# A change to a kernel

A Trainium2 kernel in raw Bass. Each change is traced through the code before it is run; then its result is given, and at the end why.

## The inputs

From the reference program:

~~~python
kernel_name = 'mk_gnn_ffn_d1_gnn_r8_c108a9'
~~~

The reference program's inputs, by name, type and shape:

~~~text
x: float32 [6250, 256]
src: int32 [206250]
dst: int32 [206250]
L0_gnn_W_heads: float32 [8, 64, 256]
L0_gnn_b_heads: float32 [8, 64]
L0_gnn_a_heads: float32 [8, 128]
L0_gnn_g_heads: float32 [8, 64]
L0_gnn_beta_heads: float32 [8, 64]
L0_gnn_W_out: float32 [256, 512]
L0_gnn_b_out: float32 [256]
L0_gnn_a_out: float32 [512]
L0_gnn_g_out: float32 [256]
L0_gnn_beta_out: float32 [256]
L0_ffn_router_w: float32 [8, 256]
L0_ffn_w1: float32 [8, 256, 256]
L0_ffn_b1: float32 [8, 256]
L0_ffn_w2: float32 [8, 256, 256]
L0_ffn_b2: float32 [8, 256]
~~~

## The kernel

This version passes the check below. Parts that the changes do not touch are left out, as marked.

~~~python
import concourse.bass as bass
from concourse import mybir
from contextlib import ExitStack
FP32 = mybir.dt.float32
BF16 = mybir.dt.bfloat16
FP16 = mybir.dt.float16
I32 = mybir.dt.int32
U16 = mybir.dt.uint16
U32 = mybir.dt.uint32
ALU = mybir.AluOpType
ACT = mybir.ActivationFunctionType
AX = mybir.AxisListType
P = 128
NODES = 6250
FEAT = 256
HEADS = 8
# ... lines 17 to 19 left out
EXPERTS = 8
LN_EPS = 1e-5
SLOPE = 0.2
NB = max(n for n in range(1, P + 1) if NODES % n == 0)
BLOCKS = NODES // NB
CHUNK_BLOCKS = 10
CHUNKS = BLOCKS // CHUNK_BLOCKS
assert CHUNKS * CHUNK_BLOCKS == BLOCKS and CHUNK_BLOCKS % 2 == 0 and BLOCKS % 2 == 0 and BLOCKS <= 64
# ... lines 28 to 30 left out
assert EVEN % 16 == 0 and EVEN < min(NB, EP)
PARTS = 6
PCOLS = ECOLS // PARTS
assert PARTS * PCOLS == ECOLS
PART_TILES = (EP * PCOLS + 2 * (P - 1) * BLOCKS) // P
GROUP = 4
HALVES = 2
MOST_TILES = (EDGES + P * BLOCKS) // P
LANE_GROUPS = 2
STEPS = -(-MOST_TILES // (GROUP * LANE_GROUPS)) * GROUP * LANE_GROUPS
COLS = -(-STEPS // P) * P
GROUPS = STEPS // GROUP
LANE_RING = 2
LANE_CHUNKS = GROUPS // LANE_GROUPS
assert LANE_CHUNKS * LANE_GROUPS == GROUPS
PIECES = 3
DST_LOW = 1024
DST_HIGHS = 8
DST_BITS = (DST_LOW * DST_HIGHS).bit_length() - 1
assert NODES <= DST_LOW * DST_HIGHS == 1 << DST_BITS and (NB + 1) * DST_HIGHS <= 1024
MAGIC = 1.5 * 2.0 ** 23
TILE_SHIFT = P.bit_length() - 1
assert 1 << TILE_SHIFT == P
SUM_BANKS = 4
assert SUM_BANKS & (SUM_BANKS - 1) == 0
NOWHERES = 2
ALONE = -(-3 * BLOCKS // GROUP)
# ... lines 58 to 63 stand in the diff
ROW2 = FEAT + 4
class Chain:
    def __init__(self, eng, sem, base=0):
        self.eng, self.sem, self.base, self.n = eng, sem, base, 0
    def mark(self, ins):
        ins.then_inc(self.sem, 1)
        self.n += 1
    def wait(self):
        self.eng.wait_ge(self.sem, self.base + self.n)
def column(ap, width):
    return ap.unsqueeze(2).to_broadcast([ap.shape[0], ap.shape[1], width])
def middle(ap, count):
    return ap.unsqueeze(1).to_broadcast([ap.shape[0], count, ap.shape[1]])
class Beside:
    def __init__(self, *works):
        self.works = [w for w in works if w is not None]
        self.due = [next(w, None) for w in self.works]
    def upto(self, step):
        while True:
            ready = [(d, n) for n, d in enumerate(self.due) if d is not None and (step is None or d <= step)]
# ... lines 84 to 87 left out
class Stage:
    def __init__(self, nc, ctx, sems, name):
        self.nc, self.ctx, self.sems, self.name = nc, ctx, sems, name
    def sb(self, name, shape, dt=FP32):
        return self.ctx.enter_context(self.nc.sbuf_tensor(f"{self.name}_{name}", shape, dt))
    def ps(self, name, shape, dt=FP32):
        return self.ctx.enter_context(self.nc.psum_tensor(f"{self.name}_{name}", shape, dt))
# ... lines 95 to 121 left out
def project_heads(nc, ctx, sems, k, x, w_heads, b_heads, a_heads, table1, s_src1, banks, spare):
    st = Stage(nc, ctx, sems, "proj")
    KF, OUT = FEAT // P, 2 * HEADS
    ROWS = 3
# ... lines 126 to 129 left out
    scale, bias = (st.sb(n, [NB, 2, CHUNK_BLOCKS]) for n in ("scale", "bias"))
    w_rows = st.sb("w_rows", [P, HD // P, FEAT])
    w_t = st.sb("w_t", [P, KF, HD])
    a_cols = st.sb("a_cols", [P, HD // P, OUT])
    wa = st.sb("wa", [P, KF, OUT])
    b_col = st.sb("b_col", [P, HD // P])
    b_wide = st.sb("b_wide", [P, HD // P, P])
    b_row = st.sb("b_row", [P, ROW1])
    b_src = st.sb("b_src", [P, HEADS])
    normed_t = st.sb("normed_t", [P, 2, KF, NB])
    rows = st.sb("rows", [P, ROWS, ROW1])
    wide_ps, small_ps, ps_t, ps_h, ps_s = banks
    turned_ps = ps_t[:, 0:KF * NB].rearrange("p (f n) -> p f n", n=NB)
    names = ("w_loaded b_loaded a_zeroed a_loaded vec var_ready std_ready is_scaled b_widened w_turned w_kept wa_made wa_kept "
             "is_normed turned turn_kept products scored rows_kept rows_made src_cleared")
    s = {n: st.sem(n) for n in names.split()}
    stored, x_loaded = [st.sem(f"stored{n}") for n in range(ROWS)], [st.sem(f"x_loaded{n}") for n in range(2)]
    def begins(b):
        return 60 + 18 * b
    def sync():
# ... lines 150 to 157 left out
        for b in range(BLOCKS):
            yield begins(b) + 34
            c = b // CHUNK_BLOCKS
            if b % CHUNK_BLOCKS == 0 and 1 <= c < CHUNKS - 1:
                sp.wait_ge(s["is_normed"], b)
                load(c + 1)
            sp.wait_ge(s["rows_made"], b + 1)
            for at in (slice(0, EVEN), slice(EVEN, NB)):
                sp.dma_start(table1[b * NB + at.start:b * NB + at.stop, :], rows[at, b % ROWS, :]).then_inc(stored[b % ROWS], 16)
        for n in range(ROWS):
            sp.wait_ge(stored[n], 32 * len(range(n, BLOCKS, ROWS)))
    def gpsimd():
# ... lines 170 to 176 left out
        for b in range(BLOCKS):
            yield begins(b) + 28
            pool.wait_ge(s["rows_kept"], b + 1)
            here = rows[0:NB, b % ROWS, :]
            pool.tensor_tensor(here, here, b_row[0:NB, :], ALU.add).then_inc(s["rows_made"], 1)
        pool.wait_ge(s["src_cleared"], 1)
        pool.tensor_tensor(s_src1[0:NB, :, :], s_src1[0:NB, :, :], middle(b_src[0:NB, :], BLOCKS), ALU.add)
    def vector():
# ... lines 185 to 188 left out
        for c in range(CHUNKS):
# ... lines 190 to 205 left out
            seq.mark(dve.reciprocal(scale[:, c % 2, :], within[:, :]))
            seq.wait()
            dve.scalar_tensor_tensor(bias[:, c % 2, :], mean[:, :], -0.5, scale[:, c % 2, :], ALU.mult, ALU.mult).then_inc(s["is_scaled"], 1)
    def scalar():
# ... lines 210 to 215 left out
        act.dma_start(b_row[:, 0:HD], flat_b.partition_broadcast(P)).then_inc(s["b_loaded"], 16)
# ... lines 217 to 219 left out
        for odd in range(PER_COLUMN):
            at = slice(odd * HDIM, (odd + 1) * HDIM)
            for side in range(2):
                first = side * HEADS + odd
                act.dma_start(flat_a[at, first:first + (HD // P - 1) * (OUT + PER_COLUMN) + 1:OUT + PER_COLUMN],
# ... lines 225 to 231 left out
        for f in range(KF):
            act.activation(wa[:, f, :], small_ps[:, f, 0:OUT], ACT.Copy)
        act.wait_ge(s["b_loaded"], 32)
        act.activation(b_src[:, :], ps_t[:, 0:HEADS], ACT.Copy)
        act.activation(b_row[:, HD:ROW1], ps_t[:, HEADS:OUT], ACT.Copy).then_inc(s["wa_kept"], 1)
        def steps():
            for c in range(CHUNKS):
                yield max(1, begins(c * CHUNK_BLOCKS) - 14), ("spread", c)
            for b in range(BLOCKS):
                yield begins(b), ("normal", b)
                yield begins(b) + 8, ("turn", b)
                yield begins(b) + 24, ("rows", b)
        for when, (what, n) in sorted(steps(), key=lambda one: one[0]):
            yield when
            if what == "spread":
                act.wait_ge(s["var_ready"], n + 1)
                act.activation(within[:, :], within[:, :], ACT.Sqrt, bias=k["eps"][0:NB, :], scale=1.0 / FEAT).then_inc(s["std_ready"], 1)
            elif what == "normal":
                c, at = n // CHUNK_BLOCKS, n % CHUNK_BLOCKS
                act.wait_ge(s["is_scaled"], c + 1)
                if n >= 2:
                    act.wait_ge(s["turned"], n - 1)
                act.activation(normed[0:NB, n % 2, :], x_raw[0:NB, c % 2, at, :], ACT.Identity, bias=bias[:, c % 2, at:at + 1],
                               scale=scale[:, c % 2, at:at + 1]).then_inc(s["is_normed"], 1)
            elif what == "turn":
                act.wait_ge(s["turned"], n + 1)
# ... lines 258 to 260 left out
            else:
# ... lines 262 to 264 left out
                if n >= ROWS:
                    act.wait_ge(stored[n % ROWS], 32 * (n // ROWS))
                act.activation(rows[0:NB, n % ROWS, 0:HD], ps_h[0:NB, :], ACT.Copy)
                act.activation(rows[0:NB, n % ROWS, HD:ROW1], ps_s[0:NB, HEADS:OUT], ACT.Copy)
                act.activation(s_src1[0:NB, n, :], ps_s[0:NB, 0:HEADS], ACT.Copy).then_inc(s["rows_kept"], 1)
    def tensor():
# ... lines 271 to 278 left out
        for f in range(KF):
            for q in range(HD // P):
                pe.matmul(small_ps[:, f, 0:OUT], w_rows[:, q, f * P:(f + 1) * P], a_cols[:, q, :], start=q == 0, stop=q == HD // P - 1)
        pe.wait_ge(s["b_widened"], 1)
        for q in range(HD // P):
            ins = pe.matmul(ps_t[:, 0:OUT], b_wide[:, q, :], a_cols[:, q, :], start=q == 0, stop=q == HD // P - 1)
# ... lines 285 to 291 left out
        for when, (what, n) in sorted(steps(), key=lambda one: one[0]):
            yield when
            if what == "turn":
                pe.wait_ge(s["is_normed"], n + 1)
# ... lines 296 to 301 left out
                ins.then_inc(s["turned"], 1)
            elif what == "product":
# ... lines 304 to 308 left out
                pe.matmul(ps_h[0:NB, :], normed_t[:, b % 2, f, :], w_t[:, f, :], start=f == 0, stop=f == KF - 1)
            else:
                for f in range(KF):
                    ins = pe.matmul(ps_s[0:NB, 0:OUT], normed_t[:, n % 2, f, :], wa[:, f, :], start=f == 0, stop=f == KF - 1)
                ins.then_inc(s["scored"], 1)
                kept["scored"] = n + 1
    kept = {"scored": 0, "w": s["w_kept"], "wa": s["wa_kept"], "rows": s["rows_kept"], "KF": KF,
            "stored": [(stored[n], 32 * len(range(n, BLOCKS, ROWS))) for n in range(ROWS)]}
    return {"sync": sync, "gpsimd": gpsimd, "vector": vector, "scalar": scalar, "tensor": tensor}, kept
PART_TIME, COPY_TIME = 164, 60
def ring_of(arena):
    return arena[:, :].rearrange("p (u j w) -> p u j w", u=HEADS_RING, j=GROUP)
# ... lines 321 to 327 left out
def sort_edges(nc, sems, k, src, dst, node_of, local_of, step_info, first_row, lane_rows, projection, arena, table, gathered):
    with ExitStack() as ctx:
# ... lines 330 to 338 left out
        left = arena[0:EP, 6 * ECOLS:HEADS_RING * GROUP * ROW1].bitcast(BF16)
# ... lines 340 to 346 left out
        before = st.sb("before", [P, P])
# ... lines 348 to 372 left out
        done = st.sb("done", [P, 1])
# ... lines 374 to 385 left out
        assert COLS <= 2048 and 64 * (DST_LOW - 1) < 65536
# ... lines 387 to 389 left out
        assert PCOLS % COLUMNS == 0 and COLUMNS % SLOTS == 0
# ... lines 391 to 396 left out
        assert END_AT <= 2 * (HEADS_RING * GROUP * ROW1 - 6 * ECOLS)
# ... lines 398 to 405 left out
        assert TURNS_OUT < SWEEPS and TB <= 4
        step_of = st.sb("step_of", [P, PARTS * TB])
        QUARTER = COLS // 4
        def later(row, rows, dt):
            at = member_all[:, row * 2 * COLS:(row + rows) * 2 * COLS]
            return at.bitcast(dt).rearrange("p (r s) -> p r s", r=rows)
        goes_to = later(0, 2, FP32)
        ROUTES = 7
        TURNED_AT = (0, COLS // P // 2 + 1, COLS // P)
        SPANS = [(at * P, to * P) for at, to in zip(TURNED_AT, TURNED_AT[1:])]
        WIDEST = max(to - at for at, to in SPANS)
        assert ROUTES * WIDEST <= 4 * COLS and WIDEST <= 1024 and ROUTES < PARTS * TB
        route = member_all[:, 0:ROUTES * WIDEST].bitcast(FP16).rearrange("p (u s) -> p u s", u=ROUTES)
        def spread_over(half):
            at, to = SPANS[half]
# ... lines 421 to 423 left out
        assert GROUP % NOWHERES == 0
# ... lines 425 to 427 left out
        block_row = st.sb("block_row", [1, STEPS + 2])
# ... lines 429 to 436 left out
        works, kept = projection(ctx, (ps_b, ps_c, ps_a[:, 1, :], ps_a[:, 0, :], ps_d[:, 1, :]),
# ... lines 438 to 452 left out
        def _(pool):
# ... lines 454 to 461 left out
            nc.gpsimd.memset(done[:, :], 0.0)
# ... lines 463 to 473 left out
            nc.gpsimd.affine_select(out=one_column[:, :], in_=one_column[:, :], compare_op=ALU.not_equal, fill=1.0,
                                    base=-P, pattern=[[1, 2 * P]], channel_multiplier=0)
            nc.gpsimd.affine_select(out=one_each[:, :], in_=one_each[:, :], compare_op=ALU.is_gt, fill=0.0,
                                    base=BLOCKS, pattern=[[0, 1]], channel_multiplier=-1)
            nc.gpsimd.affine_select(out=far[:, :], in_=far[:, :], compare_op=ALU.not_equal, fill=NOWHERE,
                                    base=-BLOCKS, pattern=[[0, 1]], channel_multiplier=1).then_inc(s["shaped"], 1)
            nc.gpsimd.tensor_tensor(row_at[:, :], k["ident"][:, 0:BLOCKS], k["ident"][:, 64:64 + BLOCKS], ALU.add).then_inc(s["laid_out"], 1)
            nc.gpsimd.memset(flat_place[:, ECOLS:], 0.0).then_inc(s["laid_out"], 1)
            pool.wait_ge(s["dst_used"], 1)
            nc.gpsimd.memset(flat_place[:, 0:ECOLS], 0.0).then_inc(s["laid_out"], 1)
            extra.upto(None)
            for part in range(PARTS):
                if part == 0:
                    pool.wait_ge(s["lane_known"], 1)
                for n in range(part * PCOLS, (part + 1) * PCOLS):
                    if n % SLOTS in SCALED:
                        made = scaled_before(n)
                        if made >= LANES_AHEAD:
                            pool.wait_ge(s["scaled"], made - LANES_AHEAD + 1)
# ... lines 493 to 503 stand in the diff
        def _(dve):
            seq = Chain(dve, s["vec"])
            dve.wait_ge(s["src_loaded"], 32)
            seq.mark(nc.vector.tensor_copy(low[:, :], src_i[:, :]))
            seq.wait()
            seq.mark(nc.vector.tensor_scalar(high[:, :], low[:, :], -(NB - 1) / 2.0, 1.0 / NB, ALU.add, ALU.mult))
            seq.wait()
            seq.mark(nc.vector.tensor_scalar(high[:, :], high[:, :], MAGIC, None, ALU.add))
            seq.wait()
            seq.mark(nc.vector.tensor_scalar(key[:, :], high[:, :], -MAGIC, None, ALU.add))
            seq.wait()
            def take_targets():
                dve.wait_ge(s["dst_loaded"], 32)
                seq.mark(nc.vector.tensor_scalar(scratch_i[:, :], dst_i[:, :], 10, None, ALU.logical_shift_right))
                nc.vector.tensor_scalar(src_i[:, :], dst_i[:, :], DST_LOW - 1, None, ALU.bitwise_and).then_inc(s["dst_used"], 1)
                dve.wait_ge(s["shaped"], 1)
                nc.vector.tensor_copy(before_b[:, :], before[0:EP, :]).then_inc(s["cast"], 1)
            def numbers():
                yield ranked_at(0, 9)
# ... lines 523 to 535 left out
            for part in range(PARTS):
# ... lines 537 to 546 left out
                seq.mark(nc.vector.tensor_copy(done_i[:, :], done[:, :]))
# ... lines 548 to 556 left out
                seq.mark(nc.vector.tensor_tensor(done[:, :], done[:, :], upto[:, PCOLS - 1:PCOLS], ALU.add))
# ... lines 558 to 589 left out
            seq.mark(nc.vector.tensor_scalar(count_i[:, :], done[:, :], float(P - 1), None, ALU.add))
# ... lines 591 to 654 left out
            blocks = block_row[:, 1:STEPS + 1]
# ... lines 656 to 661 left out
            def bank_numbers():
                dve.wait_ge(s["block_known"], 4)
                now, then = by_group(blocks), by_group(block_row[:, 2:STEPS + 2])
                first = (slice(0, ALONE), slice(0, GROUP))
                ends = (slice(ALONE, GROUPS), slice(GROUP - 1, GROUP))
                block_i = by_group(step_info[96:97, 0:STEPS])
                changed, spread = by_group(flags[:, 0, 0:STEPS]), by_group(flags[:, 1, 0:STEPS])
                before_i, after_i = by_group(turn_i[0:1, 0:STEPS]), by_group(turn_i[32:33, 0:STEPS])
                seq.mark(nc.vector.tensor_copy(step_info[96:97, 0:STEPS], blocks))
# ... lines 671 to 701 left out
                firsts, nexts = now[:, :, 0], by_group(block_row[:, 1 + GROUP:STEPS + 1])[:, :, 0]
# ... lines 703 to 713 left out
            def decode(half):
                at, to = SPANS[half]
# ... lines 716 to 726 left out
            for half, (at, to) in enumerate(SPANS):
# ... lines 728 to 739 left out
            decode(len(SPANS) - 1)
            dve.wait_ge(s["nodes_known"], len(SPANS))
            seq.wait()
        @block.scalar
        def _(act):
            nc.scalar.activation(block_row[:, :], k["iota"][0:1, 0:1].to_broadcast([1, STEPS + 2]), ACT.Copy, bias=-1.0)\
# ... lines 746 to 757 left out
            for q in range(4):
                of_step = (ps_c, ps_d)[q // 2][:, q % 2, 0:QUARTER]
                at, n = q * QUARTER, min(QUARTER, STEPS - q * QUARTER)
                nc.scalar.activation(step_info[0:1, at:at + n], of_step[32:33, 0:n], ACT.Copy)
                nc.scalar.activation(block_row[:, 1 + at:1 + at + n], of_step[0:1, 0:n], ACT.Copy, bias=-1.0).then_inc(s["block_known"], 1)
            def scale_columns(part, first, last):
                for n in range(part * PCOLS + first * COLUMNS, part * PCOLS + last * COLUMNS):
                    slot, value_at = n % SLOTS, slice(n, n + 1)
                    if slot in SCALED:
# ... lines 767 to 769 left out
                        nc.scalar.activation(by_lane[:, slot, 0, :], plain_lane[:, made % LANES_AHEAD, :], ACT.Copy, scale=low[:, value_at])
                        nc.scalar.activation(by_lane[:, slot, 1, :], plain_lane[:, made % LANES_AHEAD, :], ACT.Copy,
                                             scale=high[:, value_at]).then_inc(s["scaled"], 1)
            def take_sums(part):
# ... lines 774 to 776 left out
                nc.scalar.activation(packed[:, 0, :], ps_a[:, part % 2, 0:PART_TILES], ACT.Copy, scale=1.0 / 16)
                nc.scalar.activation(packed[:, 1, :], ps_b[:, part % 2, 0:PART_TILES], ACT.Copy, scale=64.0).then_inc(s["packed_made"], 1)
# ... lines 779 to 793 left out
            for half, turned in enumerate((ps_c, ps_d)):
                act.wait_ge(s["local_turned"], half + 1)
                for q in range(2):
                    at, to = TURNED_AT[half] + 4 * q, min(TURNED_AT[half] + 4 * (q + 1), TURNED_AT[half + 1])
                    nc.scalar.activation(lane_t[:, at:to, :], turned[:, q, 0:(to - at) * P].rearrange("p (n l) -> p n l", l=P), ACT.Copy)\
                        .then_inc(s["lane_kept"], 1)
        @block.tensor
        def _(pe):
# ... lines 802 to 806 left out
            for part in range(PARTS):
# ... lines 808 to 818 left out
                if kept["scored"]:
                    pe.wait_ge(kept["rows"], kept["scored"])
# ... lines 821 to 825 left out
                else:
                    pe.wait_ge(s["cast"], 1)
                    pe.wait_ge(s["row_ready"], 2)
                    pe.wait_ge(kept["w"], kept["KF"])
                    pe.wait_ge(kept["wa"], 1)
# ... lines 831 to 842 left out
            pe.wait_ge(kept["rows"], BLOCKS)
# ... lines 844 to 912 left out
            for half in range(len(SPANS)):
                for n in range(PARTS * TB):
                    turn, w = half * PARTS * TB + n, min(P, PART_TILES - n % TB * P)
                    pe.wait_ge(s["route_made"], turn + 1)
                    each = (SPANS[half][1] - SPANS[half][0]) // 2
# ... lines 918 to 923 left out
            for half in range(len(SPANS)):
# ... lines 925 to 927 left out
def done_by(rank):
    return STEPS if rank == BLOCKS - 1 else MOST_TILES * (rank + 1) // BLOCKS
AHEAD = 2
LATE = 8
ADDED_LATE = 3
LATE_OUT = LATE + 2 * GROUP
EACH_TURN = {"zeroed": 1, "split": 4, "is_split": 1, "hot_made": GROUPS, "turn_made": GROUPS, "scored": GROUPS, "reduced": GROUPS,
             "added": GROUPS, "leaky": GROUPS, "is_weight": GROUPS, "brought": GROUPS, "ready": STEPS, "summed": STEPS, "taken": takes_by(STEPS)}
def aggregate_heads(nc, sems, k, s, gathered, lanes_in, table, s_src, node_of, local_of, step_info, lane_rows, sums_of, beside, arena):
    with ExitStack() as ctx:
        st = Stage(nc, ctx, sems, "heads")
        row, width, heads = ROW1, HD, HEADS
        RING = HEADS_RING
        HOTS = 3
        TURNS = 3
# ... lines 943 to 945 left out
        rows = ring_of(arena)
# ... lines 947 to 955 left out
        banks = st.ps("banks", [P, SUM_BANKS * 512])
        ps_s = st.ps("ps_s", [P, 512])
        ps_k = st.ps("ps_k", [P, 512])
        near = ps_k[:, 0:2 * GROUP * heads].rearrange("p (u j h) -> p u j h", u=2, h=heads)
        iota = ps_k[:, 512 - P:512]
        EACH = PIECES * heads
        SCORES_BEHIND = 1
        works = beside(ctx, s["taken"], s["is_split"])
        block = st.block()
        @block.sync
        def _(sp):
            extra = Beside(*(work() for work in works["sync"]))
            for n in range(LANE_CHUNKS):
                extra.upto((n - LANE_RING - 1) * LANE_GROUPS * GROUP)
                if n >= LANE_RING:
                    sp.wait_ge(s["turn_made"], (n - LANE_RING + 1) * LANE_GROUPS)
                first, count = n * LANE_GROUPS * GROUP, LANE_GROUPS * GROUP
                sp.dma_start(lanes[:, n % LANE_RING, :],
                             lane_rows[first:first + count, :].rearrange("s l -> (s l)").partition_broadcast(P))\
                    .then_inc(lanes_in[n % LANE_RING], 16)
# ... lines 976 to 984 stand in the diff
            _, (bank, place) = nc.values_load_multi_w_load_instructions(
                step_info[32:33, g * 2 * GROUP + GROUP - 1:g * 2 * GROUP + GROUP + 1], engines=(engine,), min_val=0,
                max_val=SUM_BANKS * 512, skip_runtime_bounds_check_because="the sort writes them within bounds")
            return (nc.s_assert_within(bank, 0, (SUM_BANKS - 1) * 512, skip_runtime_bounds_check_because="a bank"),
                    nc.s_assert_within(place, 0, BLOCKS + NOWHERES - 1, skip_runtime_bounds_check_because="a block or none"))
        def flush_info(g, engine):
            _, found = nc.values_load_multi_w_load_instructions(
                step_info[32:33, g * 2 * GROUP:(g + 1) * 2 * GROUP], engines=(engine,), min_val=0,
                max_val=SUM_BANKS * 512, skip_runtime_bounds_check_because="the sort writes them within bounds")
            bank = [nc.s_assert_within(v, 0, (SUM_BANKS - 1) * 512, skip_runtime_bounds_check_because="a bank") for v in found[0:GROUP]]
            place = [nc.s_assert_within(v, 0, BLOCKS + NOWHERES - 1, skip_runtime_bounds_check_because="a block or none")
                     for v in found[GROUP:2 * GROUP]]
            return bank + place
        @block.vector
        def _(dve):
            seq = Chain(dve, s["split"])
            extra = Beside(*(work() for work in works["vector"]))
            def make_turn(g):
                n, part = g // LANE_GROUPS, g % LANE_GROUPS
                dve.wait_ge(lanes_in[n % LANE_RING], 16 * (n // LANE_RING + 1))
# ... lines 1005 to 1020 left out
            def add_target(g):
                dve.wait_ge(gathered[g % RING], (g // RING + 1) * 16 * GROUP)
                dve.wait_ge(s["reduced"], g + 1)
                nc.vector.tensor_tensor(score[:, g % 3, :, :], score[:, g % 3, :, :],
                                        rows[:, g % RING, :, width:width + heads], ALU.add).then_inc(s["added"], 1)
# ... lines 1026 to 1029 left out
            def weigh(g, j):
                by_head = rows[:, g % RING, j, 0:width].rearrange("p (h d) -> p h d", h=heads)
# ... lines 1032 to 1077 left out
        def _(act):
            def make_weight(g):
                act.wait_ge(s["leaky"], g + 1)
                nc.scalar.activation(weight[:, g % 3, :, :], score[:, g % 3, :, :], ACT.Exp, scale=-1.0)\
                    .then_inc(s["is_weight"], 1)
            extra = Beside(*(work() for work in works["scalar"]))
# ... lines 1084 to 1111 left out
        def _(pe):
# ... lines 1113 to 1139 left out
            extra = Beside(*(work() for work in works["tensor"]))
            for g in range(SCORE_AHEAD):
                source_scores(g)
            for g in range(GROUPS):
# ... lines 1144 to 1151 left out
                for j in range(GROUP):
# ... lines 1153 to 1159 left out
                    nc.tensor.matmul(banks[:, bass.ds(info[j], width)], hot[:, g % HOTS, j, :], rows[:, g % RING, j, 0:width],
# ... lines 1161 to 1165 left out
def aggregate_out(nc, sems, k, s, gathered, lanes_in, table, s_src, node_of, local_of, step_info, lane_rows, sums_of, beside, loads):
    with ExitStack() as ctx:
        st = Stage(nc, ctx, sems, "out")
        RING, HOTS, TURNS, BANKS = OUT_RING, 6, 10, 3
        BATCH, LEAD = 4, 6
        BATCHES = GROUPS // BATCH
        assert BATCHES * BATCH == GROUPS
        TURN_AHEAD = LEAD + BATCH
        rows = st.sb("rows", [P, RING, GROUP, ROW2])
# ... lines 1175 to 1186 left out
        gathered_base = [16 * GROUP * len(range(u, GROUPS, HEADS_RING)) if u < HEADS_RING else 0 for u in range(RING)]
# ... lines 1188 to 1197 left out
        def _(sp):
            extra = Beside(*(work() for work in works["sync"]))
# ... lines 1200 to 1213 left out
        def _(pool):
            for g in range(GROUPS):
                for j in range(GROUP):
                    step = g * GROUP + j
                    if g >= RING and j % HALVES == 0:
                        pool.wait_ge(s["summed"], base["summed"] + (g - RING) * GROUP + j + HALVES)
                    nc.gpsimd.indirect_dma_start(
                        out=rows[:, g % RING, j, :], out_offset=None, in_=table[:, :],
                        in_offset=bass.IndirectOffsetOnAxis(ap=node_of[:, step:step + 1], axis=0)).then_inc(gathered[g % RING], 16)
        @block.vector
        def _(dve):
            seq = Chain(dve, s["split"], base["split"])
            extra = Beside(*(work() for work in works["vector"]))
# ... lines 1227 to 1240 left out
            def add_target(g):
                dve.wait_ge(gathered[g % RING], gathered_base[g % RING] + (g // RING + 1) * 16 * GROUP)
                dve.wait_ge(s["reduced"], base["reduced"] + g // BATCH + 1)
                nc.vector.tensor_tensor(score[:, g % 3, :], picked[:, g // BATCH % 2, g % BATCH * GROUP:(g % BATCH + 1) * GROUP],
                                        rows[:, g % RING, :, FEAT], ALU.add).then_inc(s["added"], 1)
# ... lines 1246 to 1281 left out
            for g in range(GROUPS + 2):
# ... lines 1283 to 1294 left out
                if ADDED_LATE <= g * HALVES < STEPS // HALVES + ADDED_LATE:
# ... lines 1296 to 1306 left out
                if ADDED_LATE <= g * HALVES + 1 < STEPS // HALVES + ADDED_LATE:
# ... lines 1308 to 1311 left out
        def _(act):
            def make_weight(g):
                act.wait_ge(s["leaky"], base["leaky"] + g + 1)
                nc.scalar.activation(weight[:, g % 3, :], score[:, g % 3, :], ACT.Exp, scale=-1.0).then_inc(s["is_weight"], 1)
            extra = Beside(*(work() for work in works["scalar"]))
# ... lines 1317 to 1326 left out
        def _(pe):
# ... lines 1328 to 1337 left out
                ins.then_inc(s["scored"], 1)
            extra = Beside(*(work() for work in works["tensor"]))
            pe.wait_ge(s["is_split"], base["is_split"] + 1)
            for batch in range(LEAD // BATCH + 1):
                source_scores(batch)
            for g in range(GROUPS):
                for j in range(GROUP):
                    step, run = g * GROUP + j, (g * GROUP + j) // HALVES
                    if step % HALVES == 0 and run >= BANKS:
                        pe.wait_ge(s["taken"], base["taken"] + (run - BANKS + 1) * HALVES)
                    pe.wait_ge(s["ready"], base["ready"] + step + 1)
                    nc.tensor.matmul(banks[:, run % BANKS, step % HALVES, :], hot[:, g % HOTS, j, :], rows[:, g % RING, j, 0:FEAT],
                                     start=True, stop=True).then_inc(s["summed"], 1)
                    if j == 0 and (g + LEAD) % BATCH == 0 and g + LEAD < GROUPS:
                        source_scores((g + LEAD) // BATCH)
                    extra.upto(step)
            extra.upto(None)
def project_out(nc, ctx, sems, k, taken, src_split, s_src1, sums1, g_heads, beta_heads, w_out, b_out, a_out, first_row, table2, s_src2):
    st = Stage(nc, ctx, sems, "mid")
    OUT = FEAT + 2
# ... lines 1358 to 1365 stand in the diff
    g_col, beta_col = st.sb("g_col", [P, KQ]), st.sb("beta_col", [P, KQ])
    b_row = s_src1[:, :, :].rearrange("p b h -> p (b h)")[:, 0:OUT]
    rows = st.sb("rows", [P, ROW2])
    b_wide, ones = rows[:, 0:RQ * P].rearrange("p (r o) -> p r o", o=P), rows[:, 0:P]
    stats = st.sb("stats", [NB, HEADS, 6])
    mean, apart, within = (st.sb(n, [NB, HEADS]) for n in ("mean", "apart", "within"))
    root, newton, scale, bias = (st.sb(n, [NB, HEADS]) for n in ("root", "newton", "scale", "bias"))
    ps_t, ps_h = st.ps("ps_t", [P, 512]), st.ps("ps_h", [P, 512])
    ps_u = ps_t
    by_q = ps_t[:, 0:FRONT].rearrange("p (q n) -> p q n", n=NB)
    names = ("w_loaded b_loaded g_loaded widened ones_made w_turned w_kept wa_made wa_kept row_made row_known vec act_seq "
             "var_ready is_root scaled is_normed turned is_power is_elu products rows_made stored")
    s = {n: st.sem(n) for n in names.split()}
    def sync():
        sp = nc.sync
        yield 0
        sp.dma_start(work[:, :, :], w_out.rearrange("(q p) f -> p q f", p=P)).then_inc(s["w_loaded"], 16)
        for side in range(2):
            part = a_out[(1 - side) * FEAT:(2 - side) * FEAT]
            sp.dma_start(a_cols[:, :, side], part.rearrange("(q p) -> p q", p=P), allow_slow_non_contiguous=True)\
# ... lines 1386 to 1389 left out
        sp.dma_start(b_row[:, 0:FEAT], b_out.partition_broadcast(P)).then_inc(s["b_loaded"], 16)
        for to, part in ((g_col, g_heads), (beta_col, beta_heads)):
            sp.dma_start(to[:, :], part.rearrange("h d -> (h d)").rearrange("(q p) -> p q", p=P), allow_slow_non_contiguous=True)\
                .then_inc(s["g_loaded"], 16)
        for rank in range(BLOCKS):
            yield done_by(rank) + LATE + 32
            sp.wait_ge(s["rows_made"], rank + 1)
# ... lines 1397 to 1399 left out
            for at in (slice(0, EVEN), slice(EVEN, NB)):
                sp.dma_start(table2[bass.ds(first + at.start, at.stop - at.start), :], rows[at, :]).then_inc(s["stored"], 16)
        yield STEPS + LATE + 44
        sp.wait_ge(s["stored"], 32 * BLOCKS)
    def vector():
        dve, seq = nc.vector, Chain(nc.vector, s["vec"])
        yield 4
        dve.memset(s_src2[:, :], 0.0).then_inc(s["widened"], 1)
        yield 12
        dve.wait_ge(s["b_loaded"], 32)
        dve.tensor_copy(b_wide[:, :, :], column(b_col[:, :], P)).then_inc(s["widened"], 1)
        yield 21
        dve.wait_ge(s["wa_made"], 1)
        dve.memset(ones, 1.0).then_inc(s["ones_made"], 1)
        yield 28
        dve.wait_ge(s["row_made"], 1)
        seq.mark(dve.tensor_tensor(b_row[:, 0:FEAT], b_row[:, 0:FEAT], ps_h[:, 0:FEAT], ALU.subtract))
        seq.mark(dve.tensor_copy(b_row[:, FEAT:OUT], ps_u[:, 2 * KQ:2 * KQ + 2]))
        seq.wait()
        seq.mark(dve.memset(rows[:, FEAT + 1:ROW2], 0.0))
# ... lines 1420 to 1425 stand in the diff
            dve.wait_ge(taken, takes_by(done_by(rank)))
            for h in range(HEADS):
                seq.mark(dve.bn_stats(stats[:, h, :], sums1[0:NB, rank * HD + h * HDIM:rank * HD + (h + 1) * HDIM]))
            seq.wait()
            yield done + 4
            seq.mark(dve.tensor_tensor(mean[:, :], stats[:, :, 1], stats[:, :, 4], ALU.add))
            seq.mark(dve.tensor_tensor(apart[:, :], stats[:, :, 1], stats[:, :, 4], ALU.subtract))
            seq.mark(dve.tensor_tensor(within[:, :], stats[:, :, 2], stats[:, :, 5], ALU.add))
            seq.wait()
            seq.mark(dve.tensor_tensor(apart[:, :], apart[:, :], apart[:, :], ALU.mult))
            seq.mark(dve.tensor_scalar(mean[:, :], mean[:, :], 0.5, None, ALU.mult))
            seq.wait()
            dve.scalar_tensor_tensor(within[:, :], apart[:, :], HDIM / 4.0, within[:, :], ALU.mult, ALU.add)\
                .then_inc(s["var_ready"], 1)
            yield done + 10
            dve.wait_ge(s["is_root"], rank + 1)
            dve.wait_ge(s["var_ready"], rank + 1)
            seq.mark(dve.tensor_tensor(newton[:, :], root[:, :], root[:, :], ALU.mult))
            seq.wait()
            seq.mark(dve.scalar_tensor_tensor(newton[:, :], within[:, :], HDIM * LN_EPS, newton[:, :], ALU.add, ALU.mult))
            seq.wait()
            seq.mark(dve.tensor_scalar(newton[:, :], newton[:, :], -0.5 / HDIM, 1.5, ALU.mult, ALU.add))
            seq.wait()
            if rank:
                dve.wait_ge(s["is_normed"], SHARES * rank)
            seq.mark(dve.tensor_tensor(scale[:, :], root[:, :], newton[:, :], ALU.mult))
# ... lines 1452 to 1466 stand in the diff
        act.wait_ge(s["w_turned"], 1)
        act.activation(w_t[:, 0:2, 0:FEAT], ps_t[:, :].rearrange("p (q o) -> p q o", o=FEAT), ACT.Copy).then_inc(s["w_kept"], 1)
        yield 15
        act.activation(w_t[:, 2:4, 0:FEAT], ps_h[:, :].rearrange("p (q o) -> p q o", o=FEAT), ACT.Copy).then_inc(s["w_kept"], 1)
        yield 20
        act.wait_ge(s["wa_made"], 1)
        act.activation(w_t[:, :, FEAT:OUT], ps_u[:, 0:2 * KQ].rearrange("p (q o) -> p q o", o=2), ACT.Copy).then_inc(s["wa_kept"], 1)
        act.wait_ge(s["g_loaded"], 32)
        for rank in range(BLOCKS):
            done = done_by(rank) + LATE
            yield done + 5
            act.wait_ge(s["var_ready"], rank + 1)
            if rank:
                act.wait_ge(s["scaled"], rank)
            seq.mark(act.activation(root[:, :], within[:, :], ACT.Ln, bias=k["eps"][0:NB, :], scale=1.0 / HDIM))
            seq.wait()
            act.activation(root[:, :], root[:, :], ACT.Exp, scale=-0.5).then_inc(s["is_root"], 1)
            for part in range(SHARES):
                yield done + 10 + part
                act.wait_ge(s["scaled"], rank + 1)
                if rank:
                    act.wait_ge(s["turned"], rank)
                for h in range(part * HEADS // SHARES, (part + 1) * HEADS // SHARES):
                    ins = act.activation(normed[:, h * HDIM:(h + 1) * HDIM], sums1[0:NB, rank * HD + h * HDIM:rank * HD + (h + 1) * HDIM],
                                         ACT.Identity, bias=bias[:, h:h + 1], scale=scale[:, h:h + 1])
# ... lines 1492 to 1503 stand in the diff
        pe.wait_ge(s["w_loaded"], 48)
        for q in range(KQ):
            if q == 2:
                yield 11
            for r in range(RQ):
                at = q % 2 * FEAT + r * P
                ins = pe.transpose((ps_t, ps_h)[q // 2][:, at:at + P], work[:, r, q * P:(q + 1) * P], k["ident"][:, :])
        ins.then_inc(s["w_turned"], 1)
        yield 16
        pe.wait_ge(s["w_kept"], 1)
        for q in range(KQ):
            for r in range(RQ):
                pe.matmul(ps_u[:, 2 * q:2 * q + 2], work[:, r, q * P:(q + 1) * P], a_cols[:, r, :], start=r == 0, stop=r == RQ - 1)
        yield 17
        pe.wait_ge(s["widened"], 2)
        for r in range(RQ):
            ins = pe.matmul(ps_u[:, 2 * KQ:2 * KQ + 2], b_wide[:, r, :], a_cols[:, r, :], start=r == 0, stop=r == RQ - 1)
        ins.then_inc(s["wa_made"], 1)
        yield 23
        pe.wait_ge(s["w_kept"], 2)
        pe.wait_ge(s["wa_kept"], 1)
        pe.wait_ge(s["ones_made"], 1)
        for q in range(KQ):
            ins = pe.matmul(ps_h[:, 0:OUT], ones, w_t[:, q, :], start=q == 0, stop=q == KQ - 1)
# ... lines 1528 to 1545 stand in the diff
                    pe.wait_ge(s["row_known"], 1)
                ins = pe.matmul(ps_h[0:NB, 0:OUT], powers[:, q, :], w_t[:, q, :], start=q == 0, stop=q == KQ - 1)
            ins.then_inc(s["products"], 1)
    return {"sync": [sync], "vector": [vector], "scalar": [scalar], "tensor": [tensor]}
def experts(nc, ctx, sems, k, taken, loaded, weights_loaded, s_src1, sums2, x, g_out, beta_out, router_w, w1_sb, b1, w2_sb, b2, first_row, out):
    st = Stage(nc, ctx, sems, "moe")
    KQ = FEAT // P
    PAIRS, PAIR = BLOCKS // 2, 2 * NB
    LAST_EXPERT = PAIRS * EXPERTS - 1
    x_raw = st.sb("x_raw", [NB, 2, 2, FEAT])
    given, power, first, tokens = (st.sb(n, [NB, 2, FEAT]) for n in ("given", "power", "first", "tokens"))
    result = st.sb("result", [NB, 2, 2, FEAT])
    tokens_t = st.sb("tokens_t", [P, 2, KQ, PAIR])
    hidden = st.sb("hidden", [P, 4, KQ, PAIR])
    g_row, beta_row = st.sb("g_row", [NB, FEAT]), st.sb("beta_row", [NB, FEAT])
    b1_col = st.sb("b1_col", [P, EXPERTS, KQ])
    b2_sb = st.sb("b2_sb", [EXPERTS, FEAT])
    router_rows = st.sb("router_rows", [EXPERTS, FEAT])
    router_t = st.sb("router_t", [P, KQ, EXPERTS])
    stats = st.sb("stats", [NB, 6])
# ... lines 1566 to 1574 left out
    ps_h = st.ps("ps_h", [P, 2, 512])
    ps_y, ps_x = st.ps("ps_y", [P, 512]), st.ps("ps_x", [P, 512])
    hidden_ps = ps_h[:, :, 0:KQ * PAIR].rearrange("p b (u n) -> p b u n", n=PAIR)
    sums_ps = ps_y[0:NB, 0:2 * FEAT].rearrange("p (h f) -> p h f", f=FEAT)
    turned_ps = ps_x[:, 0:KQ * PAIR].rearrange("p (q n) -> p q n", n=PAIR)
    logits_ps = ps_x[0:NB, 0:2 * EXPERTS].rearrange("p (h e) -> p h e", e=EXPERTS)
    names = ("loaded b_loaded vec act_seq vec_body var_1 is_root_1 is_given is_power is_first var_2 is_root_2 is_base is_token turned "
# ... lines 1582 to 1584 left out
    x_loaded, stored = [st.sem(f"x_loaded{n}") for n in range(4)], [st.sem(f"stored{n}") for n in range(2)]
# ... lines 1586 to 1596 left out
    def sync():
# ... lines 1598 to 1605 left out
        def store(pair):
            sp.wait_ge(s["sums_used"], use_of(8 * pair + 7) + 1)
            for half in range(2):
                node = first_node(2 * pair + half)
                for at in (slice(0, EVEN), slice(EVEN, NB)):
                    sp.dma_start(out[bass.ds(node + at.start, at.stop - at.start), :], result[at, pair % 2, half, :])\
                        .then_inc(stored[pair % 2], 16)
# ... lines 1613 to 1617 left out
        for q in range(KQ):
            sp.dma_start(b1_col[:, :, q], b1[:, q * P:(q + 1) * P].rearrange("e p -> p e"),
                         allow_slow_non_contiguous=True).then_inc(s["b_loaded"], 16)
        for rank in range(BLOCKS):
# ... lines 1622 to 1629 left out
        for half in range(2):
            sp.wait_ge(stored[half], 64 * len(range(half, PAIRS, 2)))
    def front_vector():
        dve, seq = nc.vector, Chain(nc.vector, s["vec"])
        def finish_root(root, spread, scale):
# ... lines 1635 to 1640 left out
            seq.mark(dve.tensor_tensor(scale[:, :], root[:, :], newton[:, :], ALU.mult))
            seq.wait()
        for rank in range(BLOCKS):
            done, pair, half = done_by(rank) + LATE_OUT, rank // 2, rank % 2
            given_h, first_h = given[:, half, :], first[:, half, :]
            yield done + 3
# ... lines 1647 to 1650 left out
            yield done + 10
# ... lines 1652 to 1659 left out
            yield done + 15
            dve.wait_ge(s["is_power"], rank + 1)
# ... lines 1662 to 1665 left out
            yield done + 16
# ... lines 1667 to 1670 left out
            yield done + 21
# ... lines 1672 to 1676 left out
            if rank >= 2:
                dve.wait_ge(s["turned"], rank - 1)
            dve.tensor_scalar(tokens[:, half, :], first_h, spread_2[:, 0:1], scale_2[:, :], ALU.subtract, ALU.mult)\
                .then_inc(s["is_token"], 1)
            if pair >= 2:
                dve.wait_ge(stored[pair % 2], 64 * (pair // 2))
            dve.tensor_scalar(result[:, pair % 2, half, :], first_h, more[:, :], less[:, :], ALU.mult, ALU.subtract)\
                .then_inc(s["is_base"], 1)
            if half == 0:
                continue
            yield done + 30
# ... lines 1688 to 1691 left out
            yield done + 35
# ... lines 1693 to 1704 left out
            yield done + 36
# ... lines 1706 to 1716 left out
            yield done + 37
# ... lines 1718 to 1742 left out
    def front_scalar():
# ... lines 1744 to 1746 left out
        act.activation(router_t[:, :, :], ps_x[:, 0:KQ * EXPERTS].rearrange("p (q e) -> p q e", q=KQ), ACT.Copy).then_inc(s["router_kept"], 1)
        for rank in range(BLOCKS):
            done, pair, half = done_by(rank) + LATE_OUT, rank // 2, rank % 2
            for ready, root, spread, is_root, at in ((s["var_1"], root_1, spread_1, s["is_root_1"], 5), (s["var_2"], root_2, spread_2, s["is_root_2"], 16)):
                yield done + at
                act.wait_ge(ready, rank + 1)
                seq.mark(act.activation(root[:, :], spread[:, 1:2], ACT.Ln, bias=k["eps"][0:NB, :]))
                seq.wait()
                act.activation(root[:, :], root[:, :], ACT.Exp, scale=-0.5).then_inc(is_root, 1)
                if at == 5:
                    yield done + 10
                    act.wait_ge(s["is_given"], rank + 1)
                    act.activation(power[:, half, :], given[:, half, :], ACT.Exp).then_inc(s["is_power"], 1)
            if half == 0:
                continue
            yield done + 23
            act.wait_ge(s["turned"], rank + 1)
# ... lines 1764 to 1766 left out
            yield done + 30
            act.wait_ge(s["reduced"], pair + 1)
            act.activation(probs[:, :, :], probs[:, :, :], ACT.Exp).then_inc(s["is_prob"], 1)
            yield done + 39
# ... lines 1771 to 1774 left out
    def body_scalar():
        act = nc.scalar
        for number in range(1, LAST_EXPERT + 1, 2):
# ... lines 1778 to 1780 left out
            for one in (number - 1, number):
# ... lines 1782 to 1784 left out
                for unit in range(KQ):
                    ins = act.activation(hidden[:, one % 4, unit, :], hidden_ps[:, one % 2, unit, :], ACT.Gelu,
                                         bias=b1_col[:, one % EXPERTS, unit:unit + 1])
                ins.then_inc(s["hidden_kept"], 1)
            act.preload_act_table_set(EXP_SET)
    def front_tensor():
# ... lines 1791 to 1793 left out
        for q in range(KQ):
            ins = pe.transpose(ps_x[:, q * EXPERTS:(q + 1) * EXPERTS], router_rows[:, q * P:(q + 1) * P], k["ident"][0:EXPERTS, 0:EXPERTS])
        ins.then_inc(s["router_turned"], 1)
        for rank in range(BLOCKS):
            done, pair, half = done_by(rank) + LATE_OUT, rank // 2, rank % 2
            yield done + 21
# ... lines 1800 to 1805 left out
            for q in range(KQ):
                ins = pe.transpose(turned_ps[:, q, half * NB:(half + 1) * NB], tokens[:, half, q * P:(q + 1) * P], k["ident"][0:NB, 0:NB])
            ins.then_inc(s["turned"], 1)
            if half == 0:
                continue
            yield done + 25
            pe.wait_ge(s["turn_kept"], pair + 1)
            for h in range(2):
                for q in range(KQ):
                    ins = pe.matmul(logits_ps[:, h, :], tokens_t[:, pair % 2, q, h * NB:(h + 1) * NB], router_t[:, q, :],
                                    start=q == 0, stop=q == KQ - 1)
            ins.then_inc(s["logits"], 1)
            yield done + 37
# ... lines 1819 to 1822 left out
    def body_tensor():
        pe = nc.tensor
        def sums_of(number):
# ... lines 1826 to 1836 left out
            for h in range(2):
                for unit in range(KQ):
                    if h or unit:
                        yield sums_at(number) + 2 * h + unit + (3 if e == 0 else 0)
                    ins = pe.matmul(sums_ps[:, h, :], hidden[:, number % 4, unit, h * NB:(h + 1) * NB], w2_sb[:, unit, e, :],
                                    start=unit == 0, stop=unit == KQ - 1)
# ... lines 1843 to 1846 left out
        for number in range(LAST_EXPERT + 3):
            if number <= LAST_EXPERT:
                pair, e = number // EXPERTS, number % EXPERTS
                for unit in range(KQ):
                    for q in range(KQ):
# ... lines 1852 to 1856 left out
                        ins = pe.matmul(hidden_ps[:, number % 2, unit, :], w1_sb[:, q, e, unit * P:(unit + 1) * P],
                                        tokens_t[:, pair % 2, q, :], start=q == 0, stop=q == KQ - 1)
# ... lines 1859 to 1864 left out
def build(nc, t):
    with ExitStack() as ctx, ExitStack() as sems:
# ... lines 1867 to 1873 left out
        s_src2 = shared.sb("s_src2", [P, BLOCKS])
# ... lines 1875 to 1882 left out
        gathered = [shared.sem(f"gathered{u}") for u in range(max(HEADS_RING, OUT_RING))]
        lanes_in = [shared.sem(f"lanes_in{u}") for u in range(LANE_RING)]
        with ExitStack() as heads:
            arena = heads.enter_context(nc.sbuf_tensor("arena", [P, HEADS_RING * GROUP * ROW1], FP32))
            sort_edges(nc, sems, k, t["src"], t["dst"], node_of, local_of, step_info, first_row, lane_rows, projection, arena, table1, gathered)
            sums1 = heads.enter_context(nc.sbuf_tensor("sums1", [P, (BLOCKS + NOWHERES) * HD], FP32))
            def project(inner, taken, src_split):
                return project_out(nc, inner, sems, k, taken, src_split, s_src1, sums1, gnn["g_heads"], gnn["beta_heads"], gnn["W_out"], gnn["b_out"],
                                   gnn["a_out"], first_row, table2, s_src2)
# ... lines 1892 to 1901 left out
        aggregate_out(nc, sems, k, agg, gathered, lanes_in, table2, s_src2, node_of, local_of, step_info, lane_rows, sums2, mix, loads)
# ... lines 1903 to 1914 left out
~~~

## The check

Each version is built for the chip and then run in the instruction-level simulator with its race detector on. The run must end, and the outputs must be finite and agree with the reference within bounds. A version can fail by a data race, a semaphore race, a deadlock, NaN or inf, wrong values, a read of memory that it has not written, or a refusal by the build. The simulator fills memory that was never written with NaN and refuses most reads of bytes that still belong to an earlier tile. The race detector takes semaphore waits and drains, with what follows from them, as order. Queue order serves between TensorE's matmuls and transposes, except in the row-tile case below; on another engine it does not order a compute instruction's write after an earlier compute instruction's read, whatever the distance. It also counts as data races, when nothing orders them, two engines on one PSUM bank and 32-partition quadrant, reads included; two matmuls from different row tiles of one tiling mode into one bank and quadrant; and two Pool instructions in which different Q7 cores both read or both write the same 16 partitions, the cores being counted from each operand's start partition. A wait on an engine's compute instruction covers its earlier compute instructions. Most reads of SBUF or PSUM bytes last written under another tensor's name are refused, padding included.

## Change 1, to the kernel above

~~~diff
--- before.py
+++ after.py
@@ -58,6 +58,7 @@
 BACK = 3
 NOWHERE = 100000.0
 HEADS_RING, OUT_RING = 6, 9
+FIRST_GROUPS = 2
 assert LANE_CHUNKS % LANE_RING == 0
 EXP_SET = "natural_log_exp_and_others"
 ROW1 = HD + HEADS
@@ -493,11 +494,11 @@
                         nc.gpsimd.tensor_scalar(plain_lane[:, made % LANES_AHEAD, :], lanes_h[:, :], lane[:, n:n + 1], None, ALU.is_equal)\
                             .then_inc(s["lane_made"], 1)
             rows = ring_of(arena)
-            assert HEADS_RING * GROUP <= SPANS[0][1]
+            assert FIRST_GROUPS <= HEADS_RING and FIRST_GROUPS * GROUP <= SPANS[0][1]
             for there, count in kept["stored"]:
                 pool.wait_ge(there, count)
             pool.wait_ge(s["nodes_known"], 1)
-            for g in range(HEADS_RING):
+            for g in range(FIRST_GROUPS):
                 for j in range(GROUP):
                     gather_row(nc, rows[:, g, j, :], table, node_of, g * GROUP + j, gathered[g])
         @block.vector
@@ -976,9 +977,9 @@
             extra.upto(None)
         @block.gpsimd
         def _(pool):
-            for g in range(RING, GROUPS):
+            for g in range(FIRST_GROUPS, GROUPS):
                 for j in range(GROUP):
-                    if j % 2 == 0:
+                    if g >= RING and j % 2 == 0:
                         pool.wait_ge(s["summed"], (g - RING) * GROUP + j + 2)
                     gather_row(nc, rows[:, g % RING, j, :], table, node_of, g * GROUP + j, gathered[g % RING])
         def take_info(g, engine):
@@ -1358,8 +1359,10 @@
     RQ, KQ = FEAT // P, HD // P
     FRONT = KQ * NB
     SHARES = 4
+    assert SHARES == KQ
     work = st.sb("work", [P, RQ, HD])
     normed, powers = work[0:NB, 0, :], work[:, 1, 0:FRONT].rearrange("p (q n) -> p q n", n=NB)
+    kept = work[:, 0, 0:FRONT].rearrange("p (q n) -> p q n", n=NB)
     w_t = st.sb("w_t", [P, KQ, OUT])
     a_cols = st.sb("a_cols", [P, RQ, 2])
     b_col = st.sb("b_col", [P, RQ])
@@ -1420,6 +1423,13 @@
         dve.tensor_tensor(b_row[:, FEAT:OUT], b_row[:, FEAT:OUT], ps_h[:, FEAT:OUT], ALU.subtract).then_inc(s["row_known"], 1)
         dve.wait_ge(s["row_known"], 1)
         seq.wait()
+        def make_rows(rank):
+            dve.wait_ge(s["products"], rank + 1)
+            if rank:
+                dve.wait_ge(s["stored"], 32 * rank)
+            dve.tensor_tensor(rows[0:NB, 0:FEAT + 1], ps_h[0:NB, 0:FEAT + 1], b_row[0:NB, 0:FEAT + 1], ALU.add)
+            dve.tensor_tensor(s_src2[0:NB, rank:rank + 1], ps_h[0:NB, FEAT + 1:OUT], b_row[0:NB, FEAT + 1:OUT], ALU.add)\
+                .then_inc(s["rows_made"], 1)
         for rank in range(BLOCKS):
             done = done_by(rank) + LATE
             yield done + 3
@@ -1452,15 +1462,18 @@
             seq.wait()
             dve.scalar_tensor_tensor(bias[:, :], mean[:, :], -1.0, scale[:, :], ALU.mult, ALU.mult).then_inc(s["scaled"], 1)
             yield done + 24
+            if rank == BLOCKS - 1:
+                make_rows(rank - 1)
+                for q in range(KQ):
+                    dve.wait_ge(s["is_power"], rank + 1 + q)
+                    dve.scalar_tensor_tensor(powers[:, q, :], powers[:, q, :], 1.0, kept[:, q, :], ALU.min, ALU.add).then_inc(s["is_elu"], 1)
+                make_rows(rank)
+                continue
             dve.wait_ge(s["is_power"], rank + 1)
             dve.scalar_tensor_tensor(powers, powers, 1.0, by_q, ALU.min, ALU.add).then_inc(s["is_elu"], 1)
-            yield done + 31
-            dve.wait_ge(s["products"], rank + 1)
-            if rank:
-                dve.wait_ge(s["stored"], 32 * rank)
-            dve.tensor_tensor(rows[0:NB, 0:FEAT + 1], ps_h[0:NB, 0:FEAT + 1], b_row[0:NB, 0:FEAT + 1], ALU.add)
-            dve.tensor_tensor(s_src2[0:NB, rank:rank + 1], ps_h[0:NB, FEAT + 1:OUT], b_row[0:NB, FEAT + 1:OUT], ALU.add)\
-                .then_inc(s["rows_made"], 1)
+            if rank < BLOCKS - 2:
+                yield done + 31
+                make_rows(rank)
     def scalar():
         act, seq = nc.scalar, Chain(nc.scalar, s["act_seq"])
         yield 14
@@ -1492,12 +1505,14 @@
                 ins.then_inc(s["is_normed"], 1)
             for q in range(KQ):
                 yield done + 16 + q
-                act.wait_ge(s["turned"], rank + 1)
+                act.wait_ge(s["turned"], rank + 1 if rank < BLOCKS - 1 else rank + KQ)
                 if rank:
                     act.wait_ge(s["products"], rank)
                 act.activation(powers[:, q, :], by_q[:, q, :], ACT.Exp, bias=beta_col[:, q:q + 1], scale=g_col[:, q:q + 1])
-                ins = act.activation(by_q[:, q, :], by_q[:, q, :], ACT.Relu, bias=beta_col[:, q:q + 1], scale=g_col[:, q:q + 1])
-            ins.then_inc(s["is_power"], 1)
+                ins = act.activation((by_q if rank < BLOCKS - 1 else kept)[:, q, :], by_q[:, q, :], ACT.Relu,
+                                     bias=beta_col[:, q:q + 1], scale=g_col[:, q:q + 1])
+                if rank == BLOCKS - 1 or q == KQ - 1:
+                    ins.then_inc(s["is_power"], 1)
     def tensor():
         pe = nc.tensor
         yield 10
@@ -1528,18 +1543,23 @@
         ins.then_inc(s["row_made"], 1)
         for rank in range(BLOCKS):
             done = done_by(rank) + LATE
+            ending = rank == BLOCKS - 1
             yield done + 15
-            pe.wait_ge(s["is_normed"], SHARES * (rank + 1))
+            if not ending:
+                pe.wait_ge(s["is_normed"], SHARES * (rank + 1))
             if rank:
                 pe.wait_ge(s["is_elu"], rank)
             else:
                 pe.wait_ge(s["row_known"], 1)
             for q in range(KQ):
+                if ending:
+                    pe.wait_ge(s["is_normed"], SHARES * rank + q + 1)
                 ins = pe.transpose(by_q[:, q, :], normed[:, q * P:(q + 1) * P], k["ident"][0:NB, 0:NB])
-            ins.then_inc(s["turned"], 1)
+                if ending or q == KQ - 1:
+                    ins.then_inc(s["turned"], 1)
             for q in range(KQ):
-                yield done + 23 + q
-                pe.wait_ge(s["is_elu"], rank + 1)
+                yield max(done + 23 + q, STEPS) if rank == BLOCKS - 2 else done + 23 + q
+                pe.wait_ge(s["is_elu"], rank + 1 + (q if ending else 0))
                 if rank:
                     pe.wait_ge(s["rows_made"], rank)
                 else:
~~~

### Trace

1. The hunks, in order.
   - A constant `FIRST_GROUPS = 2` is added.
   - The sort's Pool tail gathers groups 0..1 instead of 0..5 into the `arena` ring. Its assert is rewritten.
   - The Pool loop of `aggregate_heads` starts at group 2 and waits on `summed` only for g >= 6.
   - `project_out` gains the assert `SHARES == KQ` and a view `kept` over `work[:, 0, 0:FRONT]`, the bytes that also carry `normed`.
   - `make_rows(rank)` is factored out. It touches `ps_h`, `rows`, `s_src2`, `products`, `stored` and `rows_made`.
   - The vector loop defers `make_rows(48)` into rank 49, and rank 49 does the elu per q.
   - In the scalar loop, rank 49 waits `turned` at `rank + KQ`, writes Relu to `kept`, and increments `is_power` per q.
   - In the tensor loop, rank 49 waits `is_normed` per q and increments `turned` per q. The products of rank 48 are held to step STEPS, and the products of rank 49 wait `is_elu` per q.

2. Numbers. The largest divisor of 6250 up to 128 is 125, so NB = 125 and BLOCKS = 50. `w_t[:, 0:2` and `w_t[:, 2:4` give KQ = 4, so HD = 512 and FRONT = 500; the new assert holds with SHARES = 4. `FIRST_GROUPS * GROUP` = 8, below the passing bound of 24 <= `SPANS[0][1]`.

3. Are groups 2..5 gathered too early or twice? The sort covers g = 0, 1 and the next loop covers 2..GROUPS-1, so each is gathered once. Pool passes `pool.wait_ge(s["nodes_known"], 1)` and the `kept["stored"]` waits before either part, and both precede g = 2 in its program. Nodes and table rows are therefore ordered exactly as they were for the removed gathers, and the arena slots are only written later than before.

4. Ring slots. Groups 2..5 take slots 2..5 for the first time, so no wait on `summed` is needed. g = 6, j = 0 waits `summed` >= 2, as before. `gathered[g % RING]` still reaches 64 after its first group, which `add_target` waits for with `(g // RING + 1) * 16 * GROUP`. `gathered_base` counts all groups per slot, unchanged. This hunk closes.

5. `kept` overlaps `normed`: can ACT overwrite normed values that PE has not yet transposed? Ranks 0..48 raise `turned` by one each, to 49. Rank 49 raises it four times, to 53. ACT waits `rank + KQ` = 53 before q = 0, so all four transposes are complete. Kept columns 0..124 cross no pending read. Partitions 125..127 of `work` row 0 last held W_out rows; PE's reads of those are earlier TensorE instructions, covered by the same wait. Every byte of `kept[:, q, :]` is written by Relu before DVE reads it.

6. Per-q transposes. ACT part p writes heads 2p and 2p+1, columns 128p..128p+127, and increments `is_normed`. After 49 ranks that stands at 196. PE waits 196 + q + 1 and reads columns `q * P:(q + 1) * P`, exactly that part. While PE reads part 0, ACT writes part 1 in other columns. ACT's guard before writing, `turned` >= 49, covers rank 48's transposes. The PSUM target `ps_t` was last read by DVE in rank 48's elu, and PE waits `is_elu` >= 49.

7. `is_power` and elu. Ranks 0..48 leave `is_power` = 49; rank 49 gives 50..53. DVE waits `rank + 1 + q` = 50..53, matching. The increment sits on Relu, and a wait on it covers the preceding Exp into `powers[:, q, :]`. DVE then works on column block q while ACT writes block q+1: disjoint. Both inputs are SBUF starting at partition 0, in the same quadrant, so the Vector two-input hang described in the Trainium skill does not arise. `is_elu` goes 50..53, and PE waits `rank + 1 + q`: 50..53.

8. PSUM conflict in the ending? In rank 49 ACT reads `ps_t` only after `turned` 53, PE then writes only `ps_h`, and DVE no longer reads `ps_t`, as `by_q` is replaced by `kept`. No two engines share that bank at once.

9. Deferred `make_rows(48)`: does it make a cycle? PE products of rank 48 wait `is_elu` >= 49 (DVE, rank 48) and `rows_made` >= 48 (`make_rows(47)`, since 47 < BLOCKS - 2). Neither lies behind rank 49. Then PE does rank 49's transposes. DVE at rank 49 waits `is_root`, sets `scaled`, and reaches `make_rows(48)`, waiting `products` >= 49: already in PE's queue ahead of rank 49. `stored` >= 1536 needs rank 47's store, issued from `rows_made` 48. ACT's powers wait `products` >= 49. PE's rank 49 products wait `rows_made` >= 49, which DVE produces before its elu waits. Finally `make_rows(49)` waits `products` 50 and `stored` 1568. The order is acyclic.

10. Sync could block lane loads. The rank 48 store now depends on rank 49, hence on all takes. It is emitted at done_by(48) + 40. The lane loop advances extra only to (LANE_CHUNKS - 1 - 3) * 8 = STEPS - 32. `COLS <= 2048` bounds STEPS, so STEPS - done_by(48) is at most about 41 + 7 = 48, below the 72 needed. The store always follows the last lane load. PE's rank 48 products are placed at STEPS or later, past `extra.upto(step)`, so they cannot block the main matmuls.

11. Waits lost between ranks 48 and 49 on DVE: the waits on `products` and `stored` moved later. Does bn_stats or the statistics work need them? `stats` reads of rank 48 are marked and followed by `seq.wait()`. `mean` was read by the bias op, which increments only `scaled`; ACT waited `scaled` before normalizing, and DVE waited `is_power` >= 49 before its elu, so the rank 49 write to `mean` is ordered. `scale` and `bias` have the `is_normed` >= 196 wait, and `newton` is marked. `apart` was read by the op incrementing `var_ready`, which DVE waited on.

12. `rows` and `ps_h`: `make_rows(49)` rewrites `rows` after rank 48's store (`stored` 1568). PE overwrites `ps_h` after `rows_made` 49, whose increment follows both reads. Powers of rank 48 are overwritten by ACT only after `products` 49. Sync's final 32 * 50 is still reached.

13. Weighing. No fault survives. The riskiest new access is the Relu write to `kept` over `normed`, closed by `rank + KQ` in the `turned` wait. The deferred rows come next, closed by the queue order in step 9 and the step bound in step 10. The helper `gather_row`, the `taken` bookkeeping and what else shares the extra streams are not printed. The printed lines forecast a pass.

Verdict before the run: it passes the check (chance of passing: 91 in 100).

### Result

The version passed the check.

## Why change 1 passed

A near version failed with a data race:

~~~text
PsumBankConflict: PSUM bank conflict (core 0): DVE READ(mid_ps_t) and the earlier Activation WRITE(mid_ps_t) both use PSUM bank 6, partitions 0-31, and nothing orders them: the earlier instruction is Activation instruction #4147 and engine DVE is only synchronized with Activation instructions through #4141.
Prior Instruction I-49924 : ACT Activation out=[dt.float32@mid_ps_t_set+375:[[512, 128], [1, 125]]] in=[dt.float32@mid_ps_t_set+375:[[512, 128], [1, 125]], dt.float32@mid_beta_col_set+3:[[4, 128], [1, 1]], dt.float32@mid_g_col_set+3:[[4, 128], [1, 1]], 0] func=ActivationFunctionType.Relu  update:S[mid_is_power]++1
[cut]
~~~

From that version to this one:

~~~diff
--- before.py
+++ after.py
@@ -1363,4 +1363,5 @@
     work = st.sb("work", [P, RQ, HD])
     normed, powers = work[0:NB, 0, :], work[:, 1, 0:FRONT].rearrange("p (q n) -> p q n", n=NB)
+    kept = work[:, 0, 0:FRONT].rearrange("p (q n) -> p q n", n=NB)
     w_t = st.sb("w_t", [P, KQ, OUT])
     a_cols = st.sb("a_cols", [P, RQ, 2])
@@ -1466,5 +1467,5 @@
                 for q in range(KQ):
                     dve.wait_ge(s["is_power"], rank + 1 + q)
-                    dve.scalar_tensor_tensor(powers[:, q, :], powers[:, q, :], 1.0, by_q[:, q, :], ALU.min, ALU.add).then_inc(s["is_elu"], 1)
+                    dve.scalar_tensor_tensor(powers[:, q, :], powers[:, q, :], 1.0, kept[:, q, :], ALU.min, ALU.add).then_inc(s["is_elu"], 1)
                 make_rows(rank)
                 continue
@@ -1509,5 +1510,6 @@
                     act.wait_ge(s["products"], rank)
                 act.activation(powers[:, q, :], by_q[:, q, :], ACT.Exp, bias=beta_col[:, q:q + 1], scale=g_col[:, q:q + 1])
-                ins = act.activation(by_q[:, q, :], by_q[:, q, :], ACT.Relu, bias=beta_col[:, q:q + 1], scale=g_col[:, q:q + 1])
+                ins = act.activation((by_q if rank < BLOCKS - 1 else kept)[:, q, :], by_q[:, q, :], ACT.Relu,
+                                     bias=beta_col[:, q:q + 1], scale=g_col[:, q:q + 1])
                 if rank == BLOCKS - 1 or q == KQ - 1:
                     ins.then_inc(s["is_power"], 1)
~~~

The easiest place to break was rank 49, the last one. There DVE starts the elu on block q as soon as `dve.wait_ge(s["is_power"], rank + 1 + q)` allows it, while ACT is still working on later blocks of `ps_t`.

Through rank 48, `is_power` rises once, after the last block, so ACT has left the bank before DVE reads `by_q`. With four increments that cover is gone.

The near version kept `by_q[:, q, :]` as DVE's operand. Its message names ACT's Relu at offset 375, which is 3 * 125 and so q = 3, as #4147; DVE was ordered only through #4141. With two activations per q, #4141 is the Relu of q = 0, so the DVE read is likely the elu of q = 0. The columns differ but the bank does not.

The rule, from the Trainium skill's PSUM page and the message, is that two engines may not touch one bank and 32-partition quadrant unordered.

Here Relu writes `kept` and DVE reads `kept[:, q, :]`, both in SBUF, so DVE leaves that bank alone. `kept` lies over `normed`, which is safe because ACT first waits for `turned` at `rank + KQ` = 53, when all four transposes are done.

On a chip. No chip run of this version is shown, and a pass in the simulator leaves that open.

The trace in hindsight. The forecast was right. Step 8 decided it: DVE no longer reads `ps_t` at rank 49, which is exactly what the near version's message faults. Step 5 closed the price of that choice, the overlap with `normed`: 49 + 4 = 53. The recount agrees: `is_normed` 197 to 200, `is_power` and `is_elu` 50 to 53, `stored` 1536 and 1568, and step 10's 41 + 7 = 48 below 72. The pass settles the doubts about a cycle and about Sync blocking. Step 10's remark on `extra.upto(step)` in the heads tensor loop rested partly on left-out lines; step 11's wait behind `newton` is printed, as the `seq.wait()` that opens the diff's hunk at line 1452.

To carry over. When one completion signal over a PSUM bank is split into per-block signals, check whether the consumer engine then reads that bank while the producer still works on other columns of it. If the block is moved to SBUF instead, check that the last reader of the reused bytes is waited for.
